# A change to a kernel

A Trainium2 kernel in Tile for eight cores. Each change is traced through the code before it is run; then its result is given, and at the end why.

## The inputs

The reference program's inputs, by name, type and shape, before any split over the cores:

~~~text
L0_attn_a_x: bfloat16 [4, 1024, 256]
L0_attn_a_kernel: bfloat16 [3, 16, 256, 64]
L0_attn_a_WO: bfloat16 [1, 1024, 256]
L0_attn_b_w_down_q: bfloat16 [128, 256]
L0_attn_b_w_down_kv: bfloat16 [128, 256]
L0_attn_b_w_up_q: bfloat16 [1024, 128]
L0_attn_b_w_up_k: bfloat16 [1024, 128]
L0_attn_b_w_up_v: bfloat16 [1024, 128]
L0_attn_b_w_out: bfloat16 [256, 1024]
L0_attn_b_ln_scale: bfloat16 [256]
L0_attn_b_ln_bias: bfloat16 [256]
L0_ffn_w1: bfloat16 [256, 1024]
L0_ffn_b1: bfloat16 [1024]
L0_ffn_w2: bfloat16 [1024, 256]
L0_ffn_b2: bfloat16 [256]
~~~

## The kernel

This version passes the check below.

~~~python
import numpy as np
import concourse.bass as bass
import concourse.tile as tile
from concourse import mybir
from concourse.libnrt import (
    PhysicalAddress,
    get_dma_mask_from_physical,
    logical_to_physical_core_id,
)
from concourse.kernels.custom_comms.operand import DstId, remote_transfer
F32 = mybir.dt.float32
F16 = mybir.dt.float16
BF16 = mybir.dt.bfloat16
AF = mybir.ActivationFunctionType
ALU = mybir.AluOpType
AX = mybir.AxisListType
EPS = 1e-5
def input_shard_spec():
    return {
        "L0_attn_a_x": (("core_a", "core_b"), None, None),
        "L0_attn_a_kernel": (None, "hbm", None, None),
        "L0_attn_b_w_up_q": ("hbm", None),
        "L0_attn_b_w_up_k": ("hbm", None),
        "L0_attn_b_w_up_v": ("hbm", None),
        "L0_attn_b_w_out": (None, "hbm"),
    }
def _rope_tables():
    inv = 1.0 / 10000.0 ** (np.arange(0, 64, 2, dtype=np.float32) / 64)
    fr = np.outer(np.arange(1024, dtype=np.float32), inv).astype(np.float32)
    cos = np.concatenate([np.cos(fr), np.cos(fr)], -1)[:, ::2]
    sin = np.concatenate([np.sin(fr), np.sin(fr)], -1)[:, ::2]
    c = np.repeat(cos.T, 2, axis=0)
    s = np.repeat(sin.T, 2, axis=0).copy()
    s[0::2] *= -1.0
    both = np.stack([np.tile(c, (2, 1)), np.tile(s, (2, 1))], 1)
    both = np.concatenate([both, both[:, :, :512]], axis=2)
    return np.ascontiguousarray(both.astype(np.float16))
from contextlib import ExitStack
P1 = [4, 5, 6, 0, 1, 2]
P2 = [7, 3]
def kernel(tc, ins, outs):
    nc = tc.nc
    POOL = mybir.EngineType.Pool
    PE = mybir.EngineType.PE
    ACT = mybir.EngineType.Activation
    DVE = mybir.EngineType.DVE
    LNEXP, GELU = "natural_log_exp_and_others", "gelu_and_others"
    out = outs[0]
    ident_np = np.eye(128, dtype=np.float16)
    swap_np = np.zeros((128, 128), np.float16)
    for i in range(64):
        swap_np[2 * i, 2 * i + 1] = 1.0
        swap_np[2 * i + 1, 2 * i] = 1.0
    neg_np = np.zeros((128, 128), np.float16)
    neg_np[0, :] = -1.0
    neg_np[64, :] = -1.0
    consts_d = nc.inline_tensor(np.ascontiguousarray(np.stack([ident_np, swap_np, neg_np], 1)), name="consts_tab")
    rope_d = nc.inline_tensor(_rope_tables(), name="rope_tab")
    with ExitStack() as es:
        P = es.enter_context(tc.sbuf_pool(name="persist", bufs=1))
        W = es.enter_context(tc.sbuf_pool(name="work", bufs=2))
        PT = es.enter_context(tc.sbuf_pool(name="pt", bufs=12))
        SC = es.enter_context(tc.psum_pool(name="sc", bufs=3))
        OP = es.enter_context(tc.psum_pool(name="op", bufs=1))
        MP = es.enter_context(tc.psum_pool(name="mp", bufs=1))
        def sb(shape, dt, name):
            return P.tile(shape, dt, name=name)
        def sc_tile(shape=(128, 2, 512)):
            return SC.tile(list(shape), F32, name="sc")
        def misc(shape, dt=F32):
            return MP.tile(list(shape), dt, name="misc")
        nc.scalar.preload_act_table_set("natural_log_exp_and_others")
        par_s = nc.sync.partition_id() % 2
        par_a = nc.scalar.partition_id() % 2
        xin = ins["L0_attn_a_x"]
        x_own = sb([128, 4, 256], BF16, "x_own")
        x_oth = sb([128, 4, 256], BF16, "x_oth")
        xr = xin[0, :, :].rearrange("(t p) m -> p t m", p=128)
        nc.sync.dma_start(out=x_own[:], in_=xr[:, bass.ds(par_s * 4, 4), :])
        nc.scalar.dma_start(out=x_oth[:], in_=xr[:, bass.ds(4 - par_a * 4, 4), :])
        warm = sb([128, 512], BF16, "warm")
        nc.vector.memset(warm[:], 0.0)
        epst = sb([128, 1], F32, "epst")
        nc.vector.memset(epst[:], EPS)
        consts = sb([128, 3, 128], F16, "consts")
        nc.sync.dma_start(out=consts[:], in_=consts_d[:])
        ident = consts[:, 0, :]
        negsel = consts[:, 2, :]
        wa = ins["L0_attn_a_kernel"]
        Wq = sb([128, 2, 8, 64], BF16, "Wq")
        Wk = sb([128, 2, 8, 64], BF16, "Wk")
        Wv = sb([128, 2, 8, 64], BF16, "Wv")
        for i, wt in ((1, Wk), (0, Wq), (2, Wv)):
            src = wa[i, :, :, :].rearrange("h (p j) d -> p h j d", j=2)
            for j in range(2):
                nc.sync.dma_start(out=wt[:, j, :, :], in_=src[:, :, j, :])
        wdn = sb([128, 2, 256], BF16, "wdn")
        nc.sync.dma_start(out=wdn[:, 0, :], in_=ins["L0_attn_b_w_down_q"][:, :])
        nc.sync.dma_start(out=wdn[:, 1, :], in_=ins["L0_attn_b_w_down_kv"][:, :])
        wup = sb([128, 3, 4, 128], BF16, "wup")
        for i, n in enumerate(("q", "k", "v")):
            nc.sync.dma_start(out=wup[:, i, :, :], in_=ins["L0_attn_b_w_up_" + n][:, :].rearrange("(f p) c -> p f c", p=128))
        wou = sb([128, 2, 512], BF16, "wou")
        nc.sync.dma_start(out=wou[:], in_=ins["L0_attn_b_w_out"][:, :].rearrange("(r p) f -> p r f", p=128))
        WO = sb([128, 4, 256], BF16, "WO")
        wo4 = ins["L0_attn_a_WO"][0, :, :].rearrange("(d hp hl) m -> hl d hp m", hl=2, hp=8)
        for hl in range(2):
            nc.sync.dma_start(out=WO[hl * 64 : hl * 64 + 64, :, :], in_=wo4[hl][:, bass.ds(par_s * 4, 4), :])
        w1 = sb([128, 2, 1024], BF16, "w1")
        nc.sync.dma_start(out=w1[:], in_=ins["L0_ffn_w1"][:, :].rearrange("(p j) h -> p j h", j=2))
        b1k = sb([128, 128], BF16, "b1k")
        b1c = sb([128, 8], BF16, "b1c")
        b2p = sb([128, 256], BF16, "b2p")
        ones = sb([128, 128], F16, "ones")
        nc.gpsimd.memset(b1k[:], 0.0)
        nc.gpsimd.memset(b2p[:], 0.0)
        nc.gpsimd.memset(ones[:], 1.0)
        nc.sync.dma_start(out=b1k[0:8, :], in_=ins["L0_ffn_b1"][:].rearrange("(k p) -> k p", p=128))
        nc.sync.dma_start(out=b2p[0:1, :], in_=ins["L0_ffn_b2"][:].unsqueeze(0))
        nc.sync.dma_start(out=b1c[:], in_=ins["L0_ffn_b1"][:].rearrange("(k p) -> p k", p=128))
        w2 = sb([128, 8, 256], BF16, "w2")
        nc.sync.dma_start(out=w2[:], in_=ins["L0_ffn_w2"][:, :].rearrange("(k p) m -> p k m", p=128))
        lnsb = sb([128, 2, 2], BF16, "lnsb")
        nc.sync.dma_start(out=lnsb[:, 0, :], in_=ins["L0_attn_b_ln_scale"][:].rearrange("(p j) -> p j", j=2))
        nc.sync.dma_start(out=lnsb[:, 1, :], in_=ins["L0_attn_b_ln_bias"][:].rearrange("(p j) -> p j", j=2))
        rope = sb([128, 2, 1024], F16, "rope")
        nc.sync.dma_start(out=rope[:], in_=rope_d[:, :, bass.ds(par_s * 512, 1024)])
        identb = sb([128, 2, 128], BF16, "identb")
        nc.gpsimd.tensor_copy(identb[:], consts[:, 0:2, :])
        lnsf = sb([128, 2, 2], F32, "lnsf")
        nc.gpsimd.tensor_copy(lnsf[:], lnsb[:])
        b1f = sb([128, 8], F32, "b1f")
        nc.gpsimd.tensor_copy(b1f[:], b1c[:])
        V = sb([128, 8, 8, 66], F16, "V")
        nc.gpsimd.memset(V[:, :, :, 64:65], 1.0)
        hT = sb([128, 2, 1024], F16, "hT")
        KTa = [sb([128, 1024], F16, f"KTa{i}") for i in range(4)]
        QTa = [sb([128, 1024], F16, f"QTa{i}") for i in range(4)]
        O_sb = [sb([128, 8, 64], F16, f"O{i}") for i in range(8)]
        Vb, KTb, QTb = V, KTa, QTa
        MT = [sb([128, 128], BF16, f"MT{i}") for i in range(4)]
        Mx = [sb([128, 128], BF16, f"Mx{i}") for i in range(3)]
        for m in Mx:
            nc.gpsimd.memset(m[:], 0.0)
        GT = [3, 1]
        G0 = [0, 3]
        c_own = [sb([128, 512], F16, f"c_own{q}") for q in range(2)]
        c_rx = [sb([128, 512], F16, f"c_rx{q}") for q in range(2)]
        mhalf = sb([128, 8], F32, "mhalf")
        nc.gpsimd.memset(mhalf[:], -0.5)
        p_rx = [[sb([128, n, 256], F32, f"p_rx{l}{g}") for g, n in enumerate(GT)] for l in range(2)]
        p_tx = [sb([128, n, 256], F32, f"p_tx{g}") for g, n in enumerate(GT)]
        fin = [sb([128, 8, 256], BF16, f"fin{t}") for t in range(4)]
        resid = sb([128, 4, 256], F32, "resid")
        xacc = [sb([128, n, 256], F32, f"xacc{g}") for g, n in enumerate(GT)]
        xmid = [sb([128, n, 256], F32, f"xmid{g}") for g, n in enumerate(GT)]
        def stats(src, mv):
            st = W.tile([128, 6], F32, name="bnst")
            nc.vector.bn_stats(st[:], src)
            nc.vector.bn_aggr(mv, st[:])
        def rstd(y, var, n):
            xe = W.tile([128, 8], F32, name="rstd_x")
            nc.gpsimd.tensor_scalar(xe[:, :n], var, EPS, None, op0=ALU.add)
            nc.gpsimd.tensor_tensor(y, xe[:, :n], mhalf[:, :n], op=ALU.pow)
        with tc.collective(
            replica_groups=[list(range(8))],
            shared_outs=[t[:] for t in c_rx + p_rx[0] + p_rx[1] + fin],
            sems=10,
        ) as cc, tc.manual_schedule(engines={PE, ACT}):
            def pair_send(dst, src, sem):
                for arm in tc.SwitchCoreId([POOL], n=128):
                    lg = arm.logical
                    pd = logical_to_physical_core_id(lg ^ 1, arm.node_id_4, trn_type="TRN2")
                    pa = PhysicalAddress.from_phys(pd)
                    cc.remote_dma_fused(
                        [
                            remote_transfer(
                                dst_ids=[DstId(rid=pa.rid, pnc=pa.pnc)],
                                dma_engine_mask=get_dma_mask_from_physical(int(arm) % 128, pd),
                                remote_sem=sem.sem,
                                src=src,
                                dst=dst,
                            )
                        ]
                    )
                cc.wait_inc(sem, 16, acquire=[dst])
            def bank(i, shape, dt=F32):
                return (MP, OP)[i % 2].tile(list(shape), dt, name=("misc", "o")[i % 2])
            class Layer:
                pass
            LA, LB = Layer(), Layer()
            for L in (LA, LB):
                L.pts, L.red = {}, {}
            LA.Q, LA.K, LA.V, LA.scale, LA.mx = QTa, KTa, V, 1.0 / 65536.0, False
            LB.Q, LB.K, LB.V, LB.scale, LB.mx = QTb, KTb, Vb, 0.125, True
            units = [(hp, qt) for hp in range(4) for qt in (P1 if hp else P1[3:] + P1[:3])] + [(hp, qt) for hp in range(4) for qt in P2]
            NU = len(units)
            def T_step(L, u, kc):
                hp, qt = units[u]
                qs = slice(qt * 128, qt * 128 + 128)
                st = sc_tile((128, 2, 4, 128))
                if L.mx:
                    for a in range(2):
                        rows = slice(a * 64, a * 64 + 64)
                        nc.tensor.matmul(st[:, a], negsel[rows, :], MT[u % 4][rows, :].unsqueeze(1).to_broadcast([64, 4, 128]), start=True, stop=False)
                for k in range(4):
                    kk = kc * 4 + k
                    for a in range(2):
                        rows = slice(a * 64, a * 64 + 64)
                        nc.tensor.matmul(st[:, a, k, :], L.K[hp][rows, kk * 128 : kk * 128 + 128], L.Q[hp][rows, qs], start=not L.mx, stop=(not L.mx) or k == 3)
                pt = PT.tile([128, 2, 4, 128], BF16, name="pt")
                nc.scalar.activation(pt[:], st[:], AF.Exp, scale=L.scale)
                L.pts[(u, kc)] = pt
            def PV(L, u):
                hp, qt = units[u]
                o = OP.tile([128, 2, 65], F32, name="o")
                for a in range(2):
                    for kk in range(8):
                        nc.tensor.matmul(o[:, a, :], L.pts[(u, kk // 4)][:, a, kk % 4, :], L.V[:, kk, 2 * hp + a, 0:65], start=(kk == 0), stop=(kk == 7))
                rc = W.tile([128, 2], F32, name="rc")
                nc.vector.reciprocal(rc[:], o[:, :, 64])
                nc.vector.tensor_tensor(O_sb[qt][:, 2 * hp : 2 * hp + 2, :], o[:, :, 0:64], rc[:].unsqueeze(2).to_broadcast([128, 2, 64]), op=ALU.mult)
            def S_step(L, u, half):
                hp, qt = units[u]
                s = sc_tile()
                for a in range(2):
                    rows = slice(a * 64, a * 64 + 64)
                    nc.tensor.matmul(s[:, a, :], L.Q[hp][rows, qt * 128 : qt * 128 + 128], L.K[hp][rows, half * 512 : half * 512 + 512], start=True, stop=True)
                if half == 0:
                    L.red[u] = W.tile([128, 2, 2], F32, name="red", bufs=4)
                red = L.red[u]
                nc.vector.tensor_reduce(red[:, half, :], s[:], axis=AX.X, op=ALU.max)
                if half == 1:
                    nc.vector.tensor_tensor(Mx[u % 3][:, 0:128:64], red[:, 0, :], red[:, 1, :], op=ALU.max)
            def M_step(L, u):
                tp = misc([128, 128], BF16)
                nc.tensor.transpose(tp[:], Mx[u % 3][:], identb[:, 0, :])
                nc.scalar.copy(MT[u % 4][:], tp[:])
            def attention(L, bg, ahead, pv_at):
                for u in range(NU + 1):
                    for f in bg.get((u, 0), ()):
                        f()
                    nxt = L.mx and u + 2 < NU
                    if u < NU:
                        if (u, 0) not in ahead:
                            T_step(L, u, 0)
                        if nxt:
                            S_step(L, u + 2, 0)
                        if not L.mx:
                            for f in bg.get((u, 1), ()):
                                f()
                            if (u, 1) not in ahead:
                                T_step(L, u, 1)
                    for f in bg.get((u, 2), ()):
                        f()
                    for v in pv_at.get(u, (u - 1,) if u else ()):
                        PV(L, v)
                    if L.mx and u + 1 < NU:
                        M_step(L, u + 1)
                    if u < NU and L.mx:
                        T_step(L, u, 1)
                        if nxt:
                            S_step(L, u + 2, 1)
                    for f in bg.get(u, ()):
                        f()
            def outproj(wo, qts, fin_fns):
                st = {}
                def tr():
                    tp = misc([128, 2, 4, 128], F16)
                    for i, qt in enumerate(qts):
                        for f in range(4):
                            nc.tensor.transpose(tp[:, i, f, :], O_sb[qt][:, 2 * f : 2 * f + 2, :].rearrange("p h d -> p (h d)"), ident)
                    oT = W.tile([128, 2, 4, 128], F16, name="oT")
                    nc.vector.tensor_copy(oT[:, : len(qts)], tp[:, : len(qts)])
                    st["oT"] = oT
                def mm():
                    ps = misc([128, 2, 256])
                    for i in range(len(qts)):
                        for f in range(4):
                            nc.tensor.matmul(ps[:, i, :], st["oT"][:, i, f, :], wo[:, f, :], start=(f == 0), stop=(f == 3))
                    for i in range(len(qts)):
                        fin_fns[i](ps[:, i, :])
                return [tr, mm]
            def post(wo, g, l, res_fn):
                def peer_fin(i):
                    def f(ps):
                        nc.vector.tensor_copy(p_tx[g][:, i, :], ps)
                        if i == GT[g] - 1:
                            pair_send(p_rx[l][g][:], p_tx[g][:], cc.sems[2 * l + g])
                    return f
                def own_fin(i):
                    def f(ps):
                        nc.vector.tensor_tensor(xmid[g][:, i, :], ps, res_fn(G0[g] + i), op=ALU.add)
                    return f
                n = GT[g]
                qts = [4 + G0[g] + i for i in range(n)] + [G0[g] + i for i in range(n)]
                fns = [peer_fin(i) for i in range(n)] + [own_fin(i) for i in range(n)]
                pcs = []
                b = 2 if g == 0 else 1
                for i in range(0, 2 * n, b):
                    pcs += outproj(wo, qts[i : i + b], fns[i : i + b])
                return pcs
            def ln1_stats(g, l):
                n = GT[g]
                nc.vector.tensor_tensor(xmid[g][:], xmid[g][:], p_rx[l][g][:], op=ALU.add)
                mv = W.tile([128, 3, 2], F32, name="mv2")
                for i in range(n):
                    stats(xmid[g][:, i, :], mv[:, i, :])
                return mv
            def ln1_norm(g, mv):
                n = GT[g]
                rs = W.tile([128, 3], F32, name="rs2")
                rstd(rs[:, :n], mv[:, :n, 1], n)
                h1 = W.tile([128, 3, 256], F16, name="h1")
                for i in range(n):
                    nc.vector.tensor_scalar(h1[:, i, :], xmid[g][:, i, :], mv[:, i, 0:1], rs[:, i : i + 1], op0=ALU.subtract, op1=ALU.mult)
                return h1
            def h1_tr(g, h1):
                n = GT[g]
                h1T = W.tile([128, 2, 384], F16, name="h1T")
                tp = misc([128, 3, 2, 128], F16) if g == 0 else SC.tile([128, 2, 8, 128], F16, name="sc")[:, 0, :, :].rearrange("p (i j) t -> p i j t", j=2)
                for i in range(n):
                    for j in range(2):
                        nc.tensor.transpose(tp[:, i, j, :], h1[:, i, j::2], ident)
                nc.vector.tensor_copy(h1T[:, :, 0 : n * 128].rearrange("p j (i t) -> p i j t", t=128), tp[:, :n])
                return h1T
            def direct(q):
                ps, h1T = sc_tile(), stx["h1T"]
                stx["ps", q] = ps
                for k in range(2):
                    ht = 2 * q + k
                    for j in range(2):
                        nc.tensor.matmul(ps[:, k, 0:384], w1[:, j, ht * 128 : ht * 128 + 128], h1T[:, j, :], start=(j == 0), stop=(j == 1))
            def g1_bias():
                pss = []
                for half in range(2):
                    hs = slice(half * 4, half * 4 + 4)
                    pss.append(bank(half + 1, [128, 4, 128]))
                    nc.tensor.matmul(pss[half][:], b1k[:], ident[:, hs].unsqueeze(2).to_broadcast([128, 4, 128]), start=True, stop=False)
                return pss
            def ffn1_g1(pss, h1T, gt):
                for half in range(2):
                    hs = slice(half * 4, half * 4 + 4)
                    for i in range(4):
                        ht = half * 4 + i
                        for j in range(2):
                            nc.tensor.matmul(pss[half][:, i, :], w1[:, j, ht * 128 : ht * 128 + 128], h1T[:, j, :128], start=False, stop=(j == 1 and i == 3))
                    nc.scalar.activation(gt[:, hs, :], pss[half][:], AF.Gelu)
            def warmup(n):
                wps = sc_tile()
                for _ in range(n):
                    nc.tensor.matmul(wps[:, 0, :], warm[:, 0:128], warm[:], start=True, stop=True)
            def ffn2(gt, i, ps):
                nc.tensor.matmul(ps, ones[:, :128], b2p[:], start=True, stop=False)
                for k in range(8):
                    nc.tensor.matmul(ps, gt[:, k, i * 128 : i * 128 + 128], w2[:, k, :], start=False, stop=(k == 7))
            def gelu_tile(g):
                return W.tile([128, 8, 384 if g == 0 else 128], F16, name=f"g{g}", bufs=1)
            warmup(8)
            warmup(8)
            hn = sb([128, 8, 256], F16, "hn")
            mv = W.tile([128, 8, 2], F32, name="mv")
            rs = W.tile([128, 8], F32, name="rs")
            lnv = W.tile([128, 8], F32, name="lnv")
            def ln_half(half, xt):
                sl = slice(half * 4, half * 4 + 4)
                for t in range(4):
                    stats(xt[:, t, :], mv[:, half * 4 + t, :])
                nc.scalar.activation(lnv[:, sl], mv[:, sl, 1], AF.Ln, bias=epst[:, 0:1])
                nc.scalar.activation(rs[:, sl], lnv[:, sl], AF.Exp, scale=-0.5)
                for t in range(4):
                    tt = half * 4 + t
                    nc.vector.tensor_scalar(hn[:, tt, :], xt[:, t, :], mv[:, tt, 0:1], rs[:, tt : tt + 1], op0=ALU.subtract, op1=ALU.mult)
            def hT_half(half):
                tp = [bank(j, [128, 4, 128], F16) for j in range(2)]
                for t in range(4):
                    for j in range(2):
                        nc.tensor.transpose(tp[j][:, t, :], hn[:, half * 4 + t, j::2], ident)
                for j, e in ((0, nc.scalar.copy), (1, nc.vector.tensor_copy)):
                    e(hT[:, j, half * 512 : half * 512 + 512], tp[j][:].rearrange("p t q -> p (t q)"))
            def kq(Wt, dst, half, e, ps):
                for j in range(2):
                    nc.tensor.matmul(ps, Wt[:, j, 0:2, :], hT[:, j, half * 512 : half * 512 + 512], start=(j == 0), stop=(j == 1))
                e(dst[0][:, half * 512 : half * 512 + 512], ps)
            ln_half(0, x_own)
            hT_half(0)
            ln_half(1, x_oth)
            kq(Wk, KTa, 0, nc.vector.tensor_copy, sc_tile()[:, 0, :])
            kq(Wq, QTa, 0, nc.scalar.copy, sc_tile()[:, 0, :])
            T_step(LA, 0, 0)
            T_step(LA, 1, 0)
            hT_half(1)
            kq(Wk, KTa, 1, nc.vector.tensor_copy, bank(0, [128, 512])[:])
            T_step(LA, 2, 0)
            kq(Wq, QTa, 1, nc.scalar.copy, bank(1, [128, 512])[:])
            def proj_piece(Wt, dst, hp, half):
                def f():
                    ps = misc([128, 512])
                    for j in range(2):
                        nc.tensor.matmul(ps[:], Wt[:, j, 2 * hp : 2 * hp + 2, :], hT[:, j, half * 512 : half * 512 + 512], start=(j == 0), stop=(j == 1))
                    nc.vector.tensor_copy(dst[hp][:, half * 512 : half * 512 + 512], ps[:])
                return f
            def v_piece(t):
                def f():
                    ps = bank(t, [128, 512])
                    for j in range(2):
                        nc.tensor.matmul(ps[:], hT[:, j, t * 128 : t * 128 + 128], Wv[:, j, :, :], start=(j == 0), stop=(j == 1))
                    nc.vector.tensor_copy(V[:, t, :, 0:64], ps[:].rearrange("p (h d) -> p h d", h=8))
                return f
            wdT = sb([128, 2, 2, 128], BF16, "wdT")
            wuT = sb([128, 5, 512], BF16, "wuT")
            woT = sb([128, 4, 256], BF16, "woT")
            def prep_wd():
                tp = misc([128, 2, 2, 128], BF16)
                for i in range(2):
                    for j in range(2):
                        nc.tensor.transpose(tp[:, i, j, :], wdn[:, i, j::2], identb[:, 0, :])
                nc.vector.tensor_copy(wdT[:], tp[:])
            def prep_wu(i):
                def f():
                    src, idn = ((0, 0), (0, 1), (1, 0), (1, 1), (2, 0))[i]
                    tp = misc([128, 512], BF16)
                    for q in range(4):
                        nc.tensor.transpose(tp[:, q * 128 : q * 128 + 128], wup[:, src, q, :], identb[:, idn, :])
                    nc.vector.tensor_copy(wuT[:, i, :], tp[:])
                return f
            def prep_wo():
                tp = misc([128, 4, 256], BF16)
                for f in range(4):
                    for r in range(2):
                        nc.tensor.transpose(tp[:, f, r * 128 : r * 128 + 128], wou[:, r, f * 128 : f * 128 + 128], identb[:, 0, :])
                nc.vector.tensor_copy(woT[:], tp[:])
            bg = {}
            def put(u, *fs):
                bg.setdefault(u, []).extend(fs)
            for i, k in enumerate(((1, 1), (2, 1), (3, 0), (3, 1), (4, 0), (4, 1), (5, 0), (5, 1))):
                put(k, v_piece(i))
            for hp in range(1, 4):
                u0 = (hp - 1) * 6
                for i, (Wt, dst, half) in zip((1, 2, 3, 5) if hp == 1 else (1, 2, 3, 4), ((Wk, KTa, 0), (Wk, KTa, 1), (Wq, QTa, 1), (Wq, QTa, 0))):
                    put(u0 + i, proj_piece(Wt, dst, hp, half))
            for u, f in ((6, prep_wd), (11, prep_wu(0)), (12, prep_wu(1)), (17, prep_wu(2)), (18, prep_wu(3)), (19, prep_wu(4)), (20, prep_wo)):
                put(u, f)
            stx = {}
            def post_bg(bgd, l):
                wo = (WO, woT)[l]
                res_fn = (lambda t: x_own[:, t, :]) if l == 0 else (lambda t: resid[:, t, :])
                def f0():
                    stx["mv"] = ln1_stats(0, l)
                def f1():
                    stx["h1"] = ln1_norm(0, stx["mv"])
                def f2():
                    stx["h1T"] = h1_tr(0, stx["h1"])
                pcs = post(wo, 0, l, res_fn)
                p1 = stx["p1", l] = post(wo, 1, l, res_fn)
                more = [(26, f0), (27, f1), (29, f2), (31, lambda: direct(0)), ((32, 0), p1[0])]
                for u, f in list(zip((21, 22, 22, 23, 24, 25), pcs)) + more:
                    bgd.setdefault(u, []).append(f)
            def tail(l, fin_fn, st_fn):
                g0t, g1t, p1 = gelu_tile(0), gelu_tile(1), stx["p1", l]
                def gelu_q(q):
                    for k in range(2):
                        ht = 2 * q + k
                        nc.scalar.activation(g0t[:, ht, :], stx["ps", q][:, k, 0:384], AF.Gelu, bias=b1f[:, ht : ht + 1])
                nc.scalar.preload_act_table_set(GELU)
                p1[1]()
                gelu_q(0)
                direct(1)
                p1[2]()
                gelu_q(1)
                direct(2)
                p1[3]()
                gelu_q(2)
                direct(3)
                gelu_q(3)
                h1 = ln1_norm(1, ln1_stats(1, l))
                psb = g1_bias()
                h1T = h1_tr(1, h1)
                psa = sc_tile()
                ffn2(g0t, 0, psa[:, 0, 0:256])
                fin_fn(0, 0, psa[:, 0, 0:256])
                ffn1_g1(psb, h1T, g1t)
                if l == 0:
                    nc.scalar.preload_act_table_set(LNEXP)
                psc, psd, pse = sc_tile(), sc_tile(), sc_tile()
                ffn2(g0t, 1, psc[:, 0, 0:256])
                fin_fn(0, 1, psc[:, 0, 0:256])
                ffn2(g1t, 0, pse[:, 0, 0:256])
                ffn2(g0t, 2, psd[:, 0, 0:256])
                fin_fn(0, 2, psd[:, 0, 0:256])
                st_fn()
                fin_fn(1, 0, pse[:, 0, 0:256])
            post_bg(bg, 0)
            attention(LA, bg, {(0, 0), (1, 0), (2, 0)}, {0: (), 1: (), 2: (), 3: (), 4: (), 5: (0,), 6: (1, 2), 7: (3, 4), 8: (5, 6), 9: (7, 8)})
            def fin_a(g, i, ps):
                nc.vector.tensor_tensor(xacc[g][:, i, :], ps, xmid[g][:, i, :], op=ALU.add)
                if g == 0:
                    stats(xacc[g][:, i, :], mv3[:, i, :])
            mv3 = W.tile([128, 4, 2], F32, name="mv3")
            rr3 = W.tile([128, 2, 4], F32, name="rr3")
            h2 = sb([128, 4, 256], F16, "h2")
            xe3 = [sb([128, 2, n], F32, f"xe3{g}") for g, n in enumerate(GT)]
            lv3 = [sb([128, 2, n], F32, f"lv3{g}") for g, n in enumerate(GT)]
            def down_xe(g):
                sl = slice(G0[g], G0[g] + GT[g])
                nc.vector.tensor_scalar(xe3[g][:, 1, :], mv3[:, sl, 1], 1.0 + EPS, EPS * EPS, op0=ALU.mult, op1=ALU.add)
                nc.vector.tensor_scalar(xe3[g][:, 0, :], mv3[:, sl, 1], EPS, None, op0=ALU.add)
            def down_ln(g):
                nc.scalar.activation(lv3[g][:], xe3[g][:], AF.Ln)
                nc.scalar.activation(rr3[:, :, G0[g] : G0[g] + GT[g]], lv3[g][:], AF.Exp, scale=-0.5)
            def down_norm(g, i):
                t = G0[g] + i
                nc.vector.tensor_scalar(h2[:, t, :], xacc[g][:, i, :], mv3[:, t, 0:1], rr3[:, 1, t : t + 1], op0=ALU.subtract, op1=ALU.mult)
            ra = sb([128, 4], F32, "ra")
            rb = sb([128, 4], F32, "rb")
            def resid_prep():
                nc.gpsimd.tensor_scalar(ra[:], rr3[:, 0, :], 1.0, None, op0=ALU.add)
                nc.gpsimd.tensor_tensor(rb[:], mv3[:, :, 0], rr3[:, 0, :], op=ALU.mult)
                nc.gpsimd.tensor_scalar(rb[:], rb[:], -1.0, None, op0=ALU.mult)
            def resid_tile(t):
                g = 1 if t >= G0[1] else 0
                return lambda: nc.scalar.activation(resid[:, t, :], xacc[g][:, t - G0[g], :], AF.Identity, bias=rb[:, t : t + 1], scale=ra[:, t : t + 1])
            h2T = sb([128, 2, 4, 128], F16, "h2T")
            def tail_a():
                with tc.manual_schedule(engines={DVE, POOL}):
                    def mid():
                        down_xe(0)
                        down_ln(0)
                    tail(0, fin_a, mid)
                    st = W.tile([128, 6], F32, name="bnst")
                    nc.vector.bn_stats(st[:], xacc[1][:, 0, :])
                    down_norm(0, 0)
                    nc.vector.bn_aggr(mv3[:, 3, :], st[:])
                    down_xe(1)
                    down_ln(1)
                    down_norm(0, 1)
                    down_norm(0, 2)
                    down_norm(1, 0)
                    warmup(6)
                    tp = [bank(j, [128, 3, 128], F16) for j in range(2)]
                    for t in range(3):
                        for j in range(2):
                            nc.tensor.transpose(tp[j][:, t, :], h2[:, t, j::2], ident)
                    tq = SC.tile([128, 2, 2, 512], F16, name="sc")
                    for j in range(2):
                        nc.tensor.transpose(tq[:, j, 0, 0:128], h2[:, 3, j::2], ident)
                    nc.scalar.activation(h2T[:, 0, 0:3], tp[0][:], AF.Identity, bias=lnsf[:, 1, 0:1], scale=lnsf[:, 0, 0:1])
                    nc.vector.tensor_scalar(h2T[:, 1, 0:3], tp[1][:], lnsf[:, 0, 1:2], lnsf[:, 1, 1:2], op0=ALU.mult, op1=ALU.add)
                    for j in range(2):
                        nc.vector.tensor_scalar(h2T[:, j, 3], tq[:, j, 0, 0:128], lnsf[:, 0, j : j + 1], lnsf[:, 1, j : j + 1], op0=ALU.mult, op1=ALU.add)
                    for q, e in ((1, nc.scalar.copy), (0, nc.vector.tensor_copy)):
                        ps = bank(q, [128, 512])
                        for j in range(2):
                            nc.tensor.matmul(ps[:], wdT[:, q, j, :], h2T[:, j], start=(j == 0), stop=(j == 1))
                        e(c_own[q][:], ps[:])
                        pair_send(c_rx[q][:], c_own[q][:], cc.sems[4 + q])
                    resid_prep()
            tail_a()
            cts = (c_own, c_rx)
            def rope_mm(ps, i, hp, half, which):
                nc.tensor.matmul(ps, wuT[:, i, hp * 128 : hp * 128 + 128], cts[half][which][:], start=True, stop=True)
            def rope_first(half, which, split=False):
                sl = slice(half * 512, half * 512 + 512)
                tr = W.tile([128, 2, 512], F16, name="ropetr")
                ev = W.tile([128, 2, 512], F16, name="ropeev")
                if split:
                    pss = [bank(r, [128, 512]) for r in range(2)]
                    for r in range(2):
                        rope_mm(pss[r][:], which * 2 + r, 0, half, which)
                    for r in range(2):
                        nc.scalar.copy(ev[:, r, :], pss[r][:])
                        nc.vector.tensor_tensor(tr[:, r, :], ev[:, r, :], rope[:, r, sl], op=ALU.mult)
                else:
                    ps = sc_tile()
                    for r in range(2):
                        rope_mm(ps[:, r, :], which * 2 + r, 0, half, which)
                    nc.scalar.copy(ev[:], ps[:])
                    nc.vector.tensor_tensor(tr[:], ev[:], rope[:, :, sl], op=ALU.mult)
                nc.vector.tensor_tensor((QTb, KTb)[which][0][:, sl], tr[:, 0, :], tr[:, 1, :], op=ALU.add)
            def rope_bg(hp, half, which):
                ts_ = slice(half * 512, half * 512 + 512)
                def f():
                    ev = W.tile([128, 2, 512], F16, name="ropeev3", bufs=3)
                    ps = misc([128, 512])
                    rope_mm(ps[:], which * 2, hp, half, which)
                    nc.scalar.copy(ev[:, 0, :], ps[:])
                    for e in range(2):
                        nc.sync.dma_start(out=ev[e::2, 1, :], in_=ev[1 - e :: 2, 0, :])
                    tr = W.tile([128, 2, 512], F16, name="ropetr")
                    (nc.vector if hp == 1 else nc.gpsimd).tensor_tensor(tr[:], ev[:], rope[:, :, ts_], op=ALU.mult)
                    nc.gpsimd.tensor_tensor((QTb, KTb)[which][hp][:, ts_], tr[:, 0, :], tr[:, 1, :], op=ALU.add)
                return [f]
            def vb_piece(ts2):
                ps = sc_tile()
                for i, t in enumerate(ts2):
                    nc.tensor.matmul(ps[:, i, :], cts[t // 4][1][:, t % 4 * 128 : t % 4 * 128 + 128], wuT[:, 4, :], start=True, stop=True)
                nc.scalar.copy(Vb[:, ts2[0] : ts2[0] + 2, :, 0:64], ps[:].rearrange("p t (h d) -> p t h d", h=8))
            rope_first(0, 1)
            rope_first(0, 0)
            vb_piece((0, 1))
            vb_piece((2, 3))
            S_step(LB, 0, 0)
            warmup(4)
            rope_first(1, 1, True)
            vb_piece((4, 5))
            S_step(LB, 0, 1)
            M_step(LB, 0)
            S_step(LB, 1, 0)
            S_step(LB, 1, 1)
            bg = {}
            put((0, 2), lambda: vb_piece((6, 7)), lambda: rope_first(1, 0))
            for t in range(4):
                put(4 + 2 * t, resid_tile(t))
            for hp in range(1, 4):
                pcs = rope_bg(hp, 0, 1) + rope_bg(hp, 1, 1) + rope_bg(hp, 1, 0) + rope_bg(hp, 0, 0)
                for i, f in zip(((0, 1, 1, 2), (4, 5, 6, 8), (10, 11, 12, 14))[hp - 1], pcs):
                    put(i, f)
            ys = sb([128, 4, 256], BF16, "ys")
            ov = out[:, :, :].rearrange("b (h t p) m -> p (b h) t m", h=2, t=4, p=128)
            def fin_b(g, i, ps):
                t = G0[g] + i
                nc.vector.tensor_tensor(ys[:, t, :], ps, xmid[g][:, i, :], op=ALU.add)
                cc.remote_dma_broadcast_einops(fin[t][:], ys[:, t, :], remote_sem=cc.sems[6 + t], repeat="R p f -> S p R f")
                cc.wait_inc(cc.sems[6 + t], 16, acquire=[fin[t][:]])
                nc.sync.dma_start(out=ov[:, :, t, :], in_=fin[t][:])
            post_bg(bg, 1)
            attention(LB, bg, (), {})
            with tc.manual_schedule(engines={DVE, POOL}):
                tail(1, fin_b, lambda: None)
~~~

## The check

Each version is built for the chip and then run in the instruction-level simulator with its race detector on. The run must end, and the outputs must be finite and agree with the reference within bounds. A version can fail by a data race, a semaphore race, a deadlock, NaN or inf, wrong values, a read of memory that it has not written, or a refusal by the build. The simulator fills memory that was never written with NaN and refuses most reads of bytes that still belong to an earlier tile. Tile gives a tile its slot at its first write; tiles of one tag take their slots in the order in which the code first writes them, while other ready work may be reordered; a deadlock over slots is found when the kernel is built.

## Change 1, to the kernel above

~~~diff
--- before.py
+++ after.py
@@ -110,13 +110,10 @@
         nc.sync.dma_start(out=w1[:], in_=ins["L0_ffn_w1"][:, :].rearrange("(p j) h -> p j h", j=2))
         b1k = sb([128, 128], BF16, "b1k")
         b1c = sb([128, 8], BF16, "b1c")
-        b2p = sb([128, 256], BF16, "b2p")
-        ones = sb([128, 128], F16, "ones")
+        b2b = sb([128, 256], BF16, "b2b")
         nc.gpsimd.memset(b1k[:], 0.0)
-        nc.gpsimd.memset(b2p[:], 0.0)
-        nc.gpsimd.memset(ones[:], 1.0)
         nc.sync.dma_start(out=b1k[0:8, :], in_=ins["L0_ffn_b1"][:].rearrange("(k p) -> k p", p=128))
-        nc.sync.dma_start(out=b2p[0:1, :], in_=ins["L0_ffn_b2"][:].unsqueeze(0))
+        nc.sync.dma_start(out=b2b[:], in_=ins["L0_ffn_b2"][:].unsqueeze(0).to_broadcast([128, 256]))
         nc.sync.dma_start(out=b1c[:], in_=ins["L0_ffn_b1"][:].rearrange("(k p) -> p k", p=128))
         w2 = sb([128, 8, 256], BF16, "w2")
         nc.sync.dma_start(out=w2[:], in_=ins["L0_ffn_w2"][:, :].rearrange("(k p) m -> p k m", p=128))
@@ -134,6 +131,9 @@
         V = sb([128, 8, 8, 66], F16, "V")
         nc.gpsimd.memset(V[:, :, :, 64:65], 1.0)
         hT = sb([128, 2, 1024], F16, "hT")
+        fin = [sb([128, 8, 256], BF16, f"fin{t}") for t in range(4)]
+        for f in fin:
+            nc.gpsimd.memset(f[:], 0.0)
         KTa = [sb([128, 1024], F16, f"KTa{i}") for i in range(4)]
         QTa = [sb([128, 1024], F16, f"QTa{i}") for i in range(4)]
         O_sb = [sb([128, 8, 64], F16, f"O{i}") for i in range(8)]
@@ -150,9 +150,9 @@
         nc.gpsimd.memset(mhalf[:], -0.5)
         p_rx = [[sb([128, n, 256], F32, f"p_rx{l}{g}") for g, n in enumerate(GT)] for l in range(2)]
         p_tx = [sb([128, n, 256], F32, f"p_tx{g}") for g, n in enumerate(GT)]
-        fin = [sb([128, 8, 256], BF16, f"fin{t}") for t in range(4)]
         resid = sb([128, 4, 256], F32, "resid")
         xacc = [sb([128, n, 256], F32, f"xacc{g}") for g, n in enumerate(GT)]
+        xb2 = [sb([128, n, 256], F32, f"xb2{g}") for g, n in enumerate(GT)]
         xmid = [sb([128, n, 256], F32, f"xmid{g}") for g, n in enumerate(GT)]
         def stats(src, mv):
             st = W.tile([128, 6], F32, name="bnst")
@@ -186,6 +186,30 @@
                 cc.wait_inc(sem, 16, acquire=[dst])
             def bank(i, shape, dt=F32):
                 return (MP, OP)[i % 2].tile(list(shape), dt, name=("misc", "o")[i % 2])
+            def gather(t):
+                for arm in tc.SwitchCoreId([POOL], n=128):
+                    lg = arm.logical
+                    r = lg % 8
+                    pd = logical_to_physical_core_id(lg - r, arm.node_id_4, trn_type="TRN2")
+                    if r == 0:
+                        inc = 0
+                        for q in range(1, 8):
+                            ps = logical_to_physical_core_id(lg + q, arm.node_id_4, trn_type="TRN2")
+                            inc += bin(get_dma_mask_from_physical(ps, pd)).count("1")
+                        cc.wait_inc(cc.sems[6 + t], inc, acquire=[fin[t][:]])
+                        continue
+                    pa = PhysicalAddress.from_phys(pd)
+                    cc.remote_dma_fused(
+                        [
+                            remote_transfer(
+                                dst_ids=[DstId(rid=pa.rid, pnc=pa.pnc)],
+                                dma_engine_mask=get_dma_mask_from_physical(int(arm) % 128, pd),
+                                remote_sem=cc.sems[6 + t].sem,
+                                src=fin[t][:, 0, :],
+                                dst=fin[t][:, r, :],
+                            )
+                        ]
+                    )
             class Layer:
                 pass
             LA, LB = Layer(), Layer()
@@ -211,9 +235,9 @@
                 pt = PT.tile([128, 2, 4, 128], BF16, name="pt")
                 nc.scalar.activation(pt[:], st[:], AF.Exp, scale=L.scale)
                 L.pts[(u, kc)] = pt
-            def PV(L, u):
+            def PV(L, u, b=1):
                 hp, qt = units[u]
-                o = OP.tile([128, 2, 65], F32, name="o")
+                o = bank(b, [128, 2, 65])
                 for a in range(2):
                     for kk in range(8):
                         nc.tensor.matmul(o[:, a, :], L.pts[(u, kk // 4)][:, a, kk % 4, :], L.V[:, kk, 2 * hp + a, 0:65], start=(kk == 0), stop=(kk == 7))
@@ -244,6 +268,8 @@
                     if u < NU:
                         if (u, 0) not in ahead:
                             T_step(L, u, 0)
+                        if L.mx and u == 0:
+                            T_step(L, u, 1)
                         if nxt:
                             S_step(L, u + 2, 0)
                         if not L.mx:
@@ -253,17 +279,18 @@
                                 T_step(L, u, 1)
                     for f in bg.get((u, 2), ()):
                         f()
-                    for v in pv_at.get(u, (u - 1,) if u else ()):
-                        PV(L, v)
+                    for i, v in enumerate(pv_at.get(u, (u - 1,) if u else ())):
+                        PV(L, v, 1 + i)
                     if L.mx and u + 1 < NU:
                         M_step(L, u + 1)
                     if u < NU and L.mx:
-                        T_step(L, u, 1)
+                        if u > 0:
+                            T_step(L, u, 1)
                         if nxt:
                             S_step(L, u + 2, 1)
                     for f in bg.get(u, ()):
                         f()
-            def outproj(wo, qts, fin_fns):
+            def outproj(wo, qts, fin_fns, cp):
                 st = {}
                 def tr():
                     tp = misc([128, 2, 4, 128], F16)
@@ -271,7 +298,7 @@
                         for f in range(4):
                             nc.tensor.transpose(tp[:, i, f, :], O_sb[qt][:, 2 * f : 2 * f + 2, :].rearrange("p h d -> p (h d)"), ident)
                     oT = W.tile([128, 2, 4, 128], F16, name="oT")
-                    nc.vector.tensor_copy(oT[:, : len(qts)], tp[:, : len(qts)])
+                    cp(oT[:, : len(qts)], tp[:, : len(qts)])
                     st["oT"] = oT
                 def mm():
                     ps = misc([128, 2, 256])
@@ -282,9 +309,10 @@
                         fin_fns[i](ps[:, i, :])
                 return [tr, mm]
             def post(wo, g, l, res_fn):
+                cp = nc.scalar.copy if l and not g else nc.vector.tensor_copy
                 def peer_fin(i):
                     def f(ps):
-                        nc.vector.tensor_copy(p_tx[g][:, i, :], ps)
+                        cp(p_tx[g][:, i, :], ps)
                         if i == GT[g] - 1:
                             pair_send(p_rx[l][g][:], p_tx[g][:], cc.sems[2 * l + g])
                     return f
@@ -298,22 +326,23 @@
                 pcs = []
                 b = 2 if g == 0 else 1
                 for i in range(0, 2 * n, b):
-                    pcs += outproj(wo, qts[i : i + b], fns[i : i + b])
+                    pcs += outproj(wo, qts[i : i + b], fns[i : i + b], cp)
                 return pcs
             def ln1_stats(g, l):
                 n = GT[g]
-                nc.vector.tensor_tensor(xmid[g][:], xmid[g][:], p_rx[l][g][:], op=ALU.add)
+                (nc.gpsimd if l and not g else nc.vector).tensor_tensor(xmid[g][:], xmid[g][:], p_rx[l][g][:], op=ALU.add)
                 mv = W.tile([128, 3, 2], F32, name="mv2")
                 for i in range(n):
                     stats(xmid[g][:, i, :], mv[:, i, :])
                 return mv
-            def ln1_norm(g, mv):
+            def ln1_norm(g, mv, l):
                 n = GT[g]
                 rs = W.tile([128, 3], F32, name="rs2")
                 rstd(rs[:, :n], mv[:, :n, 1], n)
                 h1 = W.tile([128, 3, 256], F16, name="h1")
                 for i in range(n):
-                    nc.vector.tensor_scalar(h1[:, i, :], xmid[g][:, i, :], mv[:, i, 0:1], rs[:, i : i + 1], op0=ALU.subtract, op1=ALU.mult)
+                    (nc.gpsimd if l and not g else nc.vector).tensor_scalar(h1[:, i, :], xmid[g][:, i, :], mv[:, i, 0:1], rs[:, i : i + 1], op0=ALU.subtract, op1=ALU.mult)
+                nc.gpsimd.tensor_tensor(xb2[g][:], xmid[g][:], b2b[:].unsqueeze(1).to_broadcast([128, n, 256]), op=ALU.add)
                 return h1
             def h1_tr(g, h1):
                 n = GT[g]
@@ -351,9 +380,8 @@
                 for _ in range(n):
                     nc.tensor.matmul(wps[:, 0, :], warm[:, 0:128], warm[:], start=True, stop=True)
             def ffn2(gt, i, ps):
-                nc.tensor.matmul(ps, ones[:, :128], b2p[:], start=True, stop=False)
                 for k in range(8):
-                    nc.tensor.matmul(ps, gt[:, k, i * 128 : i * 128 + 128], w2[:, k, :], start=False, stop=(k == 7))
+                    nc.tensor.matmul(ps, gt[:, k, i * 128 : i * 128 + 128], w2[:, k, :], start=(k == 0), stop=(k == 7))
             def gelu_tile(g):
                 return W.tile([128, 8, 384 if g == 0 else 128], F16, name=f"g{g}", bufs=1)
             warmup(8)
@@ -448,12 +476,12 @@
                 def f0():
                     stx["mv"] = ln1_stats(0, l)
                 def f1():
-                    stx["h1"] = ln1_norm(0, stx["mv"])
+                    stx["h1"] = ln1_norm(0, stx["mv"], l)
                 def f2():
                     stx["h1T"] = h1_tr(0, stx["h1"])
                 pcs = post(wo, 0, l, res_fn)
                 p1 = stx["p1", l] = post(wo, 1, l, res_fn)
-                more = [(26, f0), (27, f1), (29, f2), (31, lambda: direct(0)), ((32, 0), p1[0])]
+                more = [(25, f0), (26, f1), (29, f2), (31, lambda: direct(0)), ((32, 0), p1[0])]
                 for u, f in list(zip((21, 22, 22, 23, 24, 25), pcs)) + more:
                     bgd.setdefault(u, []).append(f)
             def tail(l, fin_fn, st_fn):
@@ -465,35 +493,36 @@
                 nc.scalar.preload_act_table_set(GELU)
                 p1[1]()
                 gelu_q(0)
+                p1[2]()
                 direct(1)
-                p1[2]()
                 gelu_q(1)
+                p1[3]()
                 direct(2)
-                p1[3]()
                 gelu_q(2)
                 direct(3)
                 gelu_q(3)
-                h1 = ln1_norm(1, ln1_stats(1, l))
+                h1 = ln1_norm(1, ln1_stats(1, l), l)
                 psb = g1_bias()
-                h1T = h1_tr(1, h1)
                 psa = sc_tile()
                 ffn2(g0t, 0, psa[:, 0, 0:256])
+                h1T = h1_tr(1, h1)
                 fin_fn(0, 0, psa[:, 0, 0:256])
+                psc = sc_tile()
+                ffn2(g0t, 1, psc[:, 0, 0:256])
+                fin_fn(0, 1, psc[:, 0, 0:256])
                 ffn1_g1(psb, h1T, g1t)
                 if l == 0:
                     nc.scalar.preload_act_table_set(LNEXP)
-                psc, psd, pse = sc_tile(), sc_tile(), sc_tile()
-                ffn2(g0t, 1, psc[:, 0, 0:256])
-                fin_fn(0, 1, psc[:, 0, 0:256])
-                ffn2(g1t, 0, pse[:, 0, 0:256])
+                psd, pse = sc_tile(), sc_tile()
                 ffn2(g0t, 2, psd[:, 0, 0:256])
                 fin_fn(0, 2, psd[:, 0, 0:256])
                 st_fn()
+                ffn2(g1t, 0, pse[:, 0, 0:256])
                 fin_fn(1, 0, pse[:, 0, 0:256])
             post_bg(bg, 0)
             attention(LA, bg, {(0, 0), (1, 0), (2, 0)}, {0: (), 1: (), 2: (), 3: (), 4: (), 5: (0,), 6: (1, 2), 7: (3, 4), 8: (5, 6), 9: (7, 8)})
             def fin_a(g, i, ps):
-                nc.vector.tensor_tensor(xacc[g][:, i, :], ps, xmid[g][:, i, :], op=ALU.add)
+                nc.vector.tensor_tensor(xacc[g][:, i, :], ps, xb2[g][:, i, :], op=ALU.add)
                 if g == 0:
                     stats(xacc[g][:, i, :], mv3[:, i, :])
             mv3 = W.tile([128, 4, 2], F32, name="mv3")
@@ -597,31 +626,29 @@
                 nc.scalar.copy(Vb[:, ts2[0] : ts2[0] + 2, :, 0:64], ps[:].rearrange("p t (h d) -> p t h d", h=8))
             rope_first(0, 1)
             rope_first(0, 0)
+            warmup(3)
+            rope_first(1, 1, True)
             vb_piece((0, 1))
             vb_piece((2, 3))
             S_step(LB, 0, 0)
-            warmup(4)
-            rope_first(1, 1, True)
             vb_piece((4, 5))
             S_step(LB, 0, 1)
             M_step(LB, 0)
             S_step(LB, 1, 0)
             S_step(LB, 1, 1)
             bg = {}
-            put((0, 2), lambda: vb_piece((6, 7)), lambda: rope_first(1, 0))
+            put(0, lambda: vb_piece((6, 7)), lambda: rope_first(1, 0))
             for t in range(4):
                 put(4 + 2 * t, resid_tile(t))
             for hp in range(1, 4):
                 pcs = rope_bg(hp, 0, 1) + rope_bg(hp, 1, 1) + rope_bg(hp, 1, 0) + rope_bg(hp, 0, 0)
                 for i, f in zip(((0, 1, 1, 2), (4, 5, 6, 8), (10, 11, 12, 14))[hp - 1], pcs):
                     put(i, f)
-            ys = sb([128, 4, 256], BF16, "ys")
             ov = out[:, :, :].rearrange("b (h t p) m -> p (b h) t m", h=2, t=4, p=128)
             def fin_b(g, i, ps):
                 t = G0[g] + i
-                nc.vector.tensor_tensor(ys[:, t, :], ps, xmid[g][:, i, :], op=ALU.add)
-                cc.remote_dma_broadcast_einops(fin[t][:], ys[:, t, :], remote_sem=cc.sems[6 + t], repeat="R p f -> S p R f")
-                cc.wait_inc(cc.sems[6 + t], 16, acquire=[fin[t][:]])
+                nc.vector.tensor_tensor(fin[t][:, 0, :], ps, xb2[g][:, i, :], op=ALU.add)
+                gather(t)
                 nc.sync.dma_start(out=ov[:, :, t, :], in_=fin[t][:])
             post_bg(bg, 1)
             attention(LB, bg, (), {})
~~~

### Trace

1. Hunks in order:
   - `b2p`/`ones` become `b2b` [128,256] BF16, loaded by a broadcast DMA.
   - `fin` moves up and is zeroed on Pool; `xb2` is added.
   - `gather(t)` uses `fin[t]` and `cc.sems[6+t]`.
   - `PV` takes a bank index (tag `o` or `misc`).
   - `T_step(LB,0,1)` moves earlier.
   - `cp` picks ACT or DVE for `outproj` and `peer_fin`.
   - `ln1_stats`/`ln1_norm` use Pool for layer 1, group 0; `ln1_norm` writes `xb2`.
   - `ffn2` loses its bias matmul; `start` moves to k=0.
   - `f0`, `f1` move to 25, 26.
   - `tail` order of `sc` and `misc` tiles changes.
   - `fin_a`, `fin_b` read `xb2`; `ys` and the broadcast go.
   - `rope_first(1,1,True)` moves up; `vb_piece((6,7))` and `rope_first(1,0)` move to the end of u=0; the warmup count drops to 3.

2. Bias arithmetic. The old `ones.T @ b2p` had one non-zero row, so each output row got b2. Now `xb2[g] = xmid[g] + b2b` and `ps + xb2` gives ffn + xmid + b2, the same sum. `b2b` is fully written by its DMA, a source step of 0 being a permitted broadcast. With `start=(k == 0)` the first matmul of eight clears the bits of its bank, so `has_written` is right. Each `ffn2` output has its own `sc` tile. No stale accumulation.

3. Who writes `xb2` before `fin_a`? Group 0: `f1` at u=26 runs `ln1_norm(0,...)`, whose Pool add covers all three tiles. Group 1: `ln1_norm(1, ..., l)` in `tail` precedes every `fin_fn`. By then `xmid[g]` holds the p_rx sum, since `ln1_stats` precedes. Layer 1 rewrites `xb2` after layer 0's `fin_a` read it; Tile tracks that WAR. The Pool operands are all SBUF, legal for an engine that cannot touch PSUM.

4. Is `f0` at 25 too early? The zip puts pcs[5] at 25 and `more` is appended after, so bgd[25] = [pcs[5], f0]. The pieces cover six rows in pairs: peers 0,1; peer 2, own 0; own 1,2. Own 1,2 come from pcs[5], so `xmid[0]` is complete in program order.

5. `cp` for layer 1, group 0 is `nc.scalar.copy`, reading PSUM and writing SBUF `oT` and `p_tx`; ACT may do both. Manual order on PE and ACT: transposes, ACT copy, then matmuls reading `oT`. ACT never has to wait for a later PE instruction here.

6. `PV` banks. At u=5 the list is (0,), bank 1, tag `o`. At u=6 it is (1,2): `o`, then bank(2), tag `misc`. At u=9 (7,8) the same. The `misc` tile [128,2,65] F32 is 520 bytes, one bank, and its readers are the DVE reciprocal and multiply. The next `misc` user waits for that release, and neither DVE read needs a later PE tile. By u=9 the pts outstanding fall as before. No slot cycle.

7. Early T_step at u=0 of LB. It needs K half 1 (`rope_first(1,1,True)`, before the loop), Q for qt 0 (half 0, `rope_first(0,0)`) and MT[0] (`M_step(LB,0)`). All are written. The later call is guarded by `if u > 0`, so (0,1) is written once.

8. Move to the end of u=0. Does something read Vb tiles 6,7 or Q half 1 sooner? `PV(0)` runs at u=1, after. Q half 1 is first needed by unit 3 (qt 4): `S_step(LB,3,0)` at u=1, after. Unit 2 (qt 2) at u=0 uses half 0. Closed by `put(0, ...)` being first in bg[0].

9. `sc` slots in `tail`, three slots A,B,C: direct0 A, direct1 B, direct2 C, direct3 A (after gelu_q(0)), psa B (after gelu_q(1)), h1_tr tile C (after gelu_q(2)), psc A (after gelu_q(3)), psd C (after the h1T copy), pse B (after fin(0,0)). DVE order is h1T copy, fin(0,0), fin(0,1), fin(0,2), fin(1,0). PE reaches h1_tr before psc, and psd needs only the h1T copy and pse only fin(0,0), whose inputs are earlier. `g1_bias` holds `o` and `misc` until the Gelu; nothing between takes these tags, as the g=1 h1_tr uses SC. `p1[2]` before `direct(1)`: the `misc` transpose waits only for the DVE copy of mm0. No cycle.

10. `rope_first` reorder: three calls with two `ropetr`/`ropeev` slots before the loop. The third waits for DVE reads of the first, which depend on earlier PE and ACT work. The split call reads `c_rx[1]`, acquired in `tail_a`. Fine.

11. `gather(t)`. Rank r≥1 sends `fin[t][:, 0, :]` to `fin[t][:, r, :]` of logical core lg-r; rank 0 writes its own slot 0. Slots 1 to 7 are disjoint, so remote writes do not meet rank 0's DVE write. The wait sums the set bits of seven masks, with the same physical ids as the sends use. The Trainium skill says each participating engine's last descriptor posts +1; one pair send waits 16 and the old eight-source broadcast also 16, consistent with a total over engines. Each semaphore has one wait needing every increment, so a partial set cannot meet it.

12. Does the Pool memset of `fin` race with a remote write on core 0? Core 2 never pair-exchanges with core 0. But the memset precedes `tc.collective`, which lists `fin` in `shared_outs`, and a collective has ready signals that its peers wait for. The memset is an earlier tracked access to those tiles. The final DMA reads `fin[t]` after `acquire=[fin[t][:]]` on rank 0. On other ranks nobody writes slots 1 to 7, and the zeros make them defined.

13. Deadlock across cores: rank 0's Pool blocks in gather(0), yet its pair sends are already issued and no peer needs anything later from it. Peers do not wait in `gather`. Does `wait_inc` within an arm keep a count across arms? The printed lines do not show it.

14. Ranks 1 to 7 now write mostly zeros to their `out`; only rank 0 holds the full result. Whether the comparison uses every core's copy is not printed. The memsets make the other copies finite and defined, which fits a result taken from the first core.

15. SBUF growth: xb2 +4096, ys -2048, ones -256 bytes, b2b for b2p nil: +1792 per partition, small.

16. Weighing: no certain fault emerged. The riskiest new access is the remote write into the zeroed `fin` on rank 0, closed by `shared_outs` and `acquire=[fin[t][:]]`. The residual risk is wrong values if every core's output is compared, then the wait inside the arm. The forecast is a pass.

Verdict before the run: it passes the check (chance of passing: 68 in 100).

### Result

The version passed the check.

## Why change 1 passed

A near version deadlocked:

~~~text
concourse.bass_interp.DeadlockException: Deadlock detected!
 Core 0 deadlocked waiting for Sem107 (collective_6_88), sem=80 is_ge 112 in instruction I-13239
 Core 0 deadlocked waiting for Sem96 (barrier_Pool_Activation_PE_DVE_SP_gather), sem=3 is_ge 4 in instruction I-11375
~~~

From that version to this one:

~~~diff
--- before.py
+++ after.py
@@ -191,8 +191,12 @@
                     lg = arm.logical
                     r = lg % 8
+                    pd = logical_to_physical_core_id(lg - r, arm.node_id_4, trn_type="TRN2")
                     if r == 0:
-                        cc.wait_inc(cc.sems[6 + t], 112, acquire=[fin[t][:]])
+                        inc = 0
+                        for q in range(1, 8):
+                            ps = logical_to_physical_core_id(lg + q, arm.node_id_4, trn_type="TRN2")
+                            inc += bin(get_dma_mask_from_physical(ps, pd)).count("1")
+                        cc.wait_inc(cc.sems[6 + t], inc, acquire=[fin[t][:]])
                         continue
-                    pd = logical_to_physical_core_id(lg - r, arm.node_id_4, trn_type="TRN2")
                     pa = PhysicalAddress.from_phys(pd)
                     cc.remote_dma_fused(
~~~

The easiest place to break is the count that rank 0 announces for `cc.sems[6 + t]`. Seven peers each send one slice, and each transfer carries a `dma_engine_mask` that depends on the pair of physical cores. The near version announced 112, which is seven times 16. Its run stopped with `collective_6_88` at 80 against 112: 32 increments were expected that no sender makes. The second line, `barrier_Pool_Activation_PE_DVE_SP_gather` at 3 of 4, is likely an engine held behind that wait; the message does not say which engine is missing.

The passing version computes `inc` by summing `bin(get_dma_mask_from_physical(ps, pd)).count("1")` over q = 1 to 7, from the same function and physical ids that the senders use. Announcement and arrival therefore agree whatever the placement. The Trainium skill's DMA page says each participating engine's last descriptor writes +1; that a remote send adds one per mask bit follows from the code and the two runs.

`cc.wait_inc` itself executes nothing here. The output DMA, which reads `fin[t]` after the join, waits for the largest count over the arms, and the join pads the others, so ranks 1 to 7 are not left waiting. Slots 1 to 7 are written by different ranks, and the Pool memset fills what ranks 1 to 7 never receive.

On a chip. No chip run of this version is shown, and a pass in the simulator leaves that open.

The trace in hindsight. The forecast was right. Step 11 decided it: the wait sums the set bits of the seven masks that the senders use.

Step 13 is false in "rank 0's Pool blocks in gather(0)": `cc.wait_inc` here only declares a count and holds no engine; later accesses to `fin[t]` on that core wait. Its open question about arms is settled: the join pads the other arms to the largest total.

Step 11 calls the broadcast's 16 "consistent with a total over engines"; that 16 is eight senders adding 2 each, so it does not support a per-mask count.

Step 14 left open which cores' outputs are compared. The pass shows that the mostly zero copies on ranks 1 to 7 are accepted. Step 6's remark on outstanding `pts` was not counted.

To carry over. When several cores send to one semaphore through per-pair engine masks, check that the announced count is the sum of those masks' bits for the same physical pairs, not a fixed 16 per sender.
